# A change to a kernel

A Trainium2 kernel in raw Bass. Each change is traced through the code before it is run; then its result is given, and at the end why.

## The inputs

From the reference program:

~~~python
kernel_name = 'mk_adj_preln_d4_adj_r2_de0d44'
~~~

The reference program's inputs, by name, type and shape:

~~~text
x: float32 [2048, 256]
adj: float32 [2048, 2048]
L0_gnn_weight: float32 [256, 256]
L0_gnn_bias: float32 [256]
L2_gnn_W: float32 [256, 1024]
L2_gnn_a: float32 [4, 512, 1]
L3_gnn_weight: float32 [256, 256]
~~~

## The kernel

This version passes the check below. Parts that the changes do not touch are left out, as marked.

~~~python
from contextlib import ExitStack
import concourse.bass as bass
from concourse import mybir
F32 = mybir.dt.float32
F16 = mybir.dt.float16
ALU = mybir.AluOpType
ACT = mybir.ActivationFunctionType
AX_X = mybir.AxisListType.X
RMAX = bass.bass_isa.ReduceOp.max
P = 128
KB = 1024
ADJ_SCALE = 256.0
H_SCALE = 16.0
W_SCALE = 16.0
P_SCALE = 4096.0
LN_EPS = 1e-5
NORM_EPS = 1e-12
SLOPE = 0.01
def gnn_stack(nc, x_d, adj_d, w0_d, b0_d, w2_d, a2_d, w3_d, out_d):
    N, D = x_d.shape
    NB = N // P
    DC = D // P
    HEADS = a2_d.shape[0]
    HD = HEADS * D
    DE = D + 1
    DS = D + 2
    QB = 4
    NQ = NB // QB
    HALF = N // 2
    HBK = NB // 2
    TG = 4
    x_rows = x_d.rearrange("(t p) d -> p t d", p=P)
    out_rows = out_d.rearrange("(t p) d -> t p d", p=P)
    adj_rows = adj_d.rearrange("(t p) n -> t p n", p=P)
    at_dram = nc.dram_tensor("adj_t_parts", (NB, P, 2 * N), F16, kind="Internal").ap()
    e_dram = nc.dram_tensor("exp_adj_t", (NB, NB, P, P), F32, kind="Internal").ap()
    u_dram = nc.dram_tensor("u_rows", (NB, HEADS, P), F32, kind="Internal").ap()
    with ExitStack() as ctx:
        def sb(name, shape, dt):
            return ctx.enter_context(nc.sbuf_tensor(name, shape, dt))
        def sem(name):
            return ctx.enter_context(nc.semaphore(name))
        x = sb("x", [P, NB, D], F32)
        ident = sb("ident", [P, P], F32)
        ident16 = sb("ident16", [P, P], F16)
        ones16 = sb("ones16", [P, P], F16)
        row_pair = sb("row_pair", [P, 2, D], F32)
        bias = row_pair[:, 0, :]
        bw_t = sb("bw_t", [P, DC, D], F16)
        neg_half = sb("neg_half", [P, NB], F32)
        stats = sb("stats", [P, NB, 6], F32)
        mean_var = sb("mean_var", [P, NB, 2], F32)
        var_eps = sb("var_eps", [P, NB], F32)
        rstd = sb("rstd", [P, NB], F32)
        deg = sb("deg", [P, NB], F32)
        dinv = sb("dinv", [P, NB], F32)
        dinv_in = sb("dinv_in", [P, NB], F32)
        dinv_out = sb("dinv_out", [P, NB], F32)
        wa_hi = sb("wa_hi", [P, DC, 2 * HEADS], F16)
# ... lines 60 to 72 left out
        ARENA = 184 * KB + 512
        arena = sb("arena", [P, ARENA // 4], F32)
        def view(off, shape, dt):
            size = 4 if dt == F32 else 2
            n = 1
            for s in shape:
                n *= s
            words = (n * size + 3) // 4
            v = arena[:, off // 4:off // 4 + words]
            if dt == F16:
                v = v.bitcast(F16)
            if len(shape) == 1:
                return v
            names = " ".join("abcd"[:len(shape)])
            return v.rearrange(f"p ({names}) -> p {names}", **{"abcd"[k]: s for k, s in enumerate(shape)})
        nat = view(0, [NB, 2, NB, P], F16)
        G0 = 128 * KB
        g_hi = view(G0, [NB, D], F16)
        g_lo = view(G0 + 8 * KB, [NB, D], F16)
        w0_f = view(G0, [DC, D], F32)
        w0_hi = view(G0 + 2 * KB, [DC, D], F16)
        w0_lo = view(G0 + 3 * KB, [DC, D], F16)
        w3_f = view(G0 + 4 * KB, [DC, D], F32)
        w3_s = view(G0 + 6 * KB, [DC, D], F16)
        hrelu = view(G0 + 8 * KB, [2, D], F32)
        hn_hi = view(G0 + 10 * KB, [2, D], F16)
        hn_lo = view(G0 + 11 * KB, [2, D], F16)
        h0_t = view(G0 + 12 * KB, [2, 2 * DC, P], F16)
        H1 = 144 * KB
        hw = view(H1, [NB, D], F32)
        h1_hi = view(H1, [NB, DS], F16)
        h1_lo = view(H1 + NB * DS * 2, [NB, D], F16)
        STG = 162 * KB
        stage = view(STG, [4, HALF], F32)
        LN = 178 * KB
        ln_relu = view(LN, [2, D], F32)
        nat_max = view(LN + 2 * KB, [N], F16)
        JUNK = 12
        junk = view(LN, [JUNK, P], F32)
        HT = HEADS * NB * DS * 2
        H2T = 2 * HT + 48 * KB
        at = view(0, [2, 2, NB, P], F16)
# ... lines 115 to 126 left out
        PR = 2 * HT
# ... lines 128 to 130 left out
        U = PR + 16 * KB
# ... lines 132 to 140 left out
        up_t = view(RING3 + 32 * KB, [P], F32)
        e_in = view(RING3 + 40 * KB, [NB, QB * P], F32)
        EARLY = 4
        ps = ctx.enter_context(nc.psum_tensor("ps", [P, 8, 512], F32))
        def ps16(bank):
            return ps[:, bank, :].bitcast(F16)
        x_in = sem("x_in")
        w0_in = sem("w0_in")
        w2_in = sem("w2_in")
        consts = sem("consts")
        ident_zero = sem("ident_zero")
        half_in = [sem(f"half_in{k}") for k in range(4)]
        nat_hi_done = sem("nat_hi_done")
        nat_lo_done = sem("nat_lo_done")
        deg_done = sem("deg_done")
# ... lines 156 to 158 left out
        dv = sem("dv")
        stats_done = sem("stats_done")
        rstd_done = sem("rstd_done")
        w3_signed = sem("w3_signed")
        w3_t_ps = sem("w3_t_ps")
        w3_t_done = sem("w3_t_done")
        w0_hi_done = sem("w0_hi_done")
        w0_lo_done = sem("w0_lo_done")
        relu0 = sem("relu0")
        h0_hi_done = sem("h0_hi_done")
        h0_lo_done = sem("h0_lo_done")
        h0_t_ps = sem("h0_t_ps")
        h0_t_done = sem("h0_t_done")
        hw_ps = sem("hw_ps")
        hw_done = sem("hw_done")
        deg_copied = sem("deg_copied")
        dinv_done = sem("dinv_done")
        dinv_scaled = sem("dinv_scaled")
        g_hi_done = sem("g_hi_done")
        g_lo_done = sem("g_lo_done")
        y_ps = sem("y_ps")
# ... lines 180 to 245 left out
        block = ctx.enter_context(nc.Block())
        @block.sync
        def _(sp):
            sp.dma_start(x[:, :, :], x_rows).then_inc(x_in, 16)
            sp.dma_start(w0_f, w0_d.rearrange("(c p) d -> p c d", p=P)).then_inc(w0_in, 16)
            sp.dma_start(w3_f, w3_d.rearrange("(c p) d -> p c d", p=P)).then_inc(w0_in, 16)
            sp.dma_start(bias, b0_d.partition_broadcast(P)).then_inc(w0_in, 16)
            def load_pass1(i, first):
                for b in range(2):
                    for s in range(2):
                        k = 2 * b + s
                        if not first:
                            sp.wait_ge(nat_lo_done, 4 * i + k - 3)
                        sp.dma_start(stage[:, k, :], adj_rows[2 * i + b][:, s * HALF:(s + 1) * HALF]
                                     ).then_inc(half_in[k], 16)
            load_pass1(0, True)
            with nc.sync.Fori(1, NB // 2) as i:
                load_pass1(i, False)
            def load_pass2(i, b, first):
                for s in range(2):
                    k = 2 * b + s
                    if first:
                        sp.wait_ge(nat_lo_done, 4 * (NB // 2 - 1) + k + 1)
                    else:
                        sp.wait_ge(t_ps, 2 * (4 * (i - 1) + k) + 2)
                    sp.dma_start(stage[:, k, :], adj_rows[2 * i + b][:, s * HALF:(s + 1) * HALF]
                                 ).then_inc(half_in[k], 16)
            def store_block(i, b):
                sp.wait_ge(at_lo_done, 4 * (2 * i + b) + 4)
# ... lines 275 to 279 left out
            for b in range(2):
                load_pass2(0, b, True)
            sp.wait_ge(y_ps, 10)
            sp.wait_ge(amax_part, 1)
            sp.dma_start(w2_f, w2_d.rearrange("(c p) m -> p c m", p=P)).then_inc(w2_in, 16)
# ... lines 285 to 320 left out
            def store_out(i, k):
                sp.wait_ge(o_done, 4 * i + k + 1)
                sp.dma_start(out_rows[4 * i + k], x[:, 4 * i + k, :]).then_inc(out_sent, 16)
# ... lines 324 to 333 left out
        def _(pool):
            nc.gpsimd.memset(ident[:, :], 0.0).then_inc(ident_zero, 1)
            nc.gpsimd.memset(ones16[:, :], 1.0).then_inc(consts, 1)
            nc.gpsimd.memset(neg_half[:, :], -0.5).then_inc(consts, 1)
            pool.wait_ge(ident_zero, 1)
            nc.gpsimd.affine_select(out=ident[:, :], in_=ident[:, :], compare_op=ALU.not_equal, fill=1.0,
                                    base=0, pattern=[[-1, P]], channel_multiplier=1).then_inc(ident_zero, 1)
            pool.wait_ge(ident_zero, 2)
            nc.gpsimd.tensor_copy(ident16[:, :], ident[:, :]).then_inc(consts, 1)
            pool.wait_ge(consts, 3)
            pool.wait_ge(stats_done, 1)
            nc.gpsimd.tensor_tensor(rstd[:, :], var_eps[:, :], neg_half[:, :], ALU.pow).then_inc(rstd_done, 1)
            pool.wait_ge(deg_copied, 1)
            nc.gpsimd.tensor_tensor(dinv[:, :], deg[:, :], neg_half[:, :], ALU.pow).then_inc(dinv_done, 1)
            for half in range(2):
                with nc.gpsimd.Fori(half * HBK, (half + 1) * HBK) as i:
                    pool.wait_ge(ve1, i + 1)
                    nc.gpsimd.tensor_tensor(rstd[:, bass.ds(i, 1)], var_eps[:, bass.ds(i, 1)],
                                            neg_half[:, 0:1], ALU.pow).then_inc(rs1, 1)
                if half == 0:
                    pool.wait_ge(amax_part, 1)
                    nc.gpsimd.partition_all_reduce(amax[:, 1:2], amax[:, 0:1], P, RMAX).then_inc(amax_all, 1)
            with nc.gpsimd.Fori(0, NB // 2) as i:
                for b in range(2):
                    pool.wait_ge(n_done, 2 * i + b + 1)
                    nc.gpsimd.tensor_tensor(row_n[:, b, 1:2], row_n[:, b, 0:1], neg_half[:, 0:1],
                                            ALU.pow).then_inc(c_done, 1)
                    pool.wait_ge(ve2, 2 * i + b + 1)
                    nc.gpsimd.tensor_tensor(row_n[:, b, 7:8], row_n[:, b, 6:7], neg_half[:, 0:1],
                                            ALU.pow).then_inc(rs2, 1)
            pool.wait_ge(dmax_part, 1)
            nc.gpsimd.partition_all_reduce(dmax[:, 1, :], dmax[:, 0, :], P, RMAX).then_inc(dmax_all, 1)
            for group in range(NQ * HEADS - 1):
                q = group // HEADS
                pool.wait_ge(head_scaled, (group + 1) * QB)
                nc.gpsimd.dma_start(x[:, QB * q:QB * (q + 1), :], head_out[:, :, :], accum_op=ALU.add
                                    ).then_inc(head_added, 16)
        @block.tensor
        def _(pe):
            mm = nc.tensor.matmul
            pe.wait_ge(consts, 3)
            pe.wait_ge(w3_signed, 1)
            for c in range(DC):
                for oc in range(DC):
                    ins = nc.tensor.transpose(ps16(0)[:, (c * DC + oc) * P:(c * DC + oc + 1) * P],
                                              w3_s[:, oc, c * P:(c + 1) * P], ident16[:, :])
            ins.then_inc(w3_t_ps, 1)
            def degrees(j, first, last):
                pe.wait_ge(nat_lo_done, 2 * j + 2)
                for q in range(4):
                    for part in range(2):
                        ins = mm(ps[:, 4 + q, :].rearrange("p (a n) -> p a n", a=4), ones16[:, :],
                                 nat[:, 4 * q:4 * q + 4, part, j, :],
                                 start=(first and part == 0), stop=(last and part == 1))
                return ins
            def h0_transposes(t, b):
                pe.wait_ge(h0_lo_done, t + 1)
                pe.wait_ge(h0_hi_done, t + 1)
                for part, src in enumerate((hn_hi, hn_lo)):
                    for c in range(DC):
                        ins = nc.tensor.transpose(ps16(b)[:, (part * DC + c) * P:(part * DC + c + 1) * P],
                                                  src[:, b, c * P:(c + 1) * P], ident16[:, :])
                ins.then_inc(h0_t_ps, 1)
            def h0_products(t, b, first):
                pe.wait_ge(h0_t_done, t + 1)
                if not first:
                    pe.wait_ge(hw_done, t - 1)
                n = 0
                for ha, wb in ((0, w0_hi), (0, w0_lo), (1, w0_hi)):
                    for c in range(DC):
                        ins = mm(ps[:, 2 + b, 0:D], h0_t[:, b, ha * DC + c, :], wb[:, c, :],
                                 start=(n == 0), stop=(n == 5))
                        n += 1
                ins.then_inc(hw_ps, 1)
            pe.wait_ge(w3_t_done, 1)
            pe.wait_ge(w0_lo_done, 1)
            def load_step(i, first, last):
                for b in range(2):
                    t = 2 * i + b
                    if not (last and b == 1):
                        h0_transposes(t + 1, 1 - b)
                    h0_products(t, b, first)
                    if not (first and b == 0):
                        degrees(t - 1, first and b == 1, False)
            h0_transposes(0, 0)
            load_step(0, True, False)
            with nc.tensor.Fori(1, NB // 2 - 1) as i:
                load_step(i, False, False)
            load_step(NB // 2 - 1, False, True)
            degrees(NB - 1, False, True).then_inc(deg_done, 1)
            def layer0(i, first, only=(0, 1)):
                for b in only:
                    ib = 2 * i + b
                    if not first:
                        pe.wait_ge(y_taken, 2 * i + b - 1)
                    for j in range(NB):
                        if first and b == 0:
                            pe.wait_ge(g_lo_done, j + 1)
                        mm(ps[:, 2 + b, 0:D], nat[:, ib, 0, j, :], g_hi[:, j, :], start=(j == 0), stop=False)
                        mm(ps[:, 2 + b, 0:D], nat[:, ib, 0, j, :], g_lo[:, j, :], start=False, stop=False)
                        ins = mm(ps[:, 2 + b, 0:D], nat[:, ib, 1, j, :], g_hi[:, j, :], start=False,
                                 stop=(j == NB - 1))
                    ins.then_inc(y_ps, 1)
            layer0(0, True)
            with nc.tensor.Fori(1, NB // 2 - 1) as i:
                layer0(i, False)
            def transpose_group(i, b, g, first):
                if g % 2 == 0:
                    k = 2 * b + g // 2
                    pe.wait_ge(half_in[k], 16 * (NB // 2) + 16 * (i + 1))
                if not (first and g < 2):
                    n = 4 * (2 * i + b) + g
                    pe.wait_ge(mask_done, n - 1)
                    pe.wait_ge(e_done, n - 1)
                for a in range(TG):
                    jb = TG * g + a
                    ins = nc.tensor.transpose(ps[:, 4 + g % 2, a * P:(a + 1) * P],
                                              stage[:, 2 * b + g // 2, (jb % HBK) * P:(jb % HBK + 1) * P],
                                              ident[:, :])
                ins.then_inc(t_ps, 1)
# ... lines 454 to 581 left out
            def binary_product(q, pair, bank, bat):
                pe.wait_ge(ba_t_done, 2 * q + pair + 1)
                for k in range(2 * DC):
                    ins = mm(ps[:, bank, (k // DC) * D:(k // DC + 1) * D], bat[:, pair, k, :],
                             bw_t[:, k % DC, :], start=(k % DC == 0), stop=(k % DC == DC - 1))
                ins.then_inc(xw_ps, 1)
            def quarter(q, first):
                for head in range(HEADS):
                    head_products(q, head, first)
            for q in range(NQ):
                quarter(q, q == 0)
            def layer3_products(k, blocks):
                for j in blocks:
                    mm(ps[:, k, 0:D], at3[:, k, 0, j, :], xw[:, j, :], start=(j == 0), stop=False)
                    ins = mm(ps[:, k, 0:D], at3[:, k, 1, j, :], xw[:, j, :], start=False, stop=(j == NB - 1))
                return ins
# ... lines 598 to 615 left out
        @block.scalar
        def _(act):
            copy = ACT.Copy
            act.wait_ge(w0_in, 48)
            nc.scalar.activation(w0_hi, w0_f, copy, scale=W_SCALE).then_inc(w0_hi_done, 1)
            act.wait_ge(w3_t_ps, 1)
            nc.scalar.activation(bw_t[:, :, :].rearrange("p c d -> p (c d)"), ps16(0)[:, 0:DC * D], copy
                                 ).then_inc(w3_t_done, 1)
            def adj_high(j, s, k, need):
                act.wait_ge(half_in[k], need)
                nc.scalar.activation(nat[:, s * HBK:(s + 1) * HBK, 0, j, :],
                                     stage[:, k, :].rearrange("p (a n) -> p a n", a=HBK), copy,
                                     scale=ADJ_SCALE).then_inc(nat_hi_done, 1)
            def h0_turned(t, b, first):
                act.wait_ge(h0_t_ps, t + 1)
                if not first:
                    act.wait_ge(hw_ps, t - 1)
                nc.scalar.activation(h0_t[:, b, :, :].rearrange("p a n -> p (a n)"),
                                     ps16(b)[:, 0:2 * DC * P], copy).then_inc(h0_t_done, 1)
            def hw_copy(t, b):
                act.wait_ge(hw_ps, t + 1)
                nc.scalar.activation(hw[:, t, :], ps[:, 2 + b, 0:D], copy,
                                     scale=1.0 / (H_SCALE * W_SCALE)).then_inc(hw_done, 1)
            def load_step(i, first, last):
                for b in range(2):
                    t = 2 * i + b
                    adj_high(t, 0, 2 * b, 16 * (i + 1))
                    adj_high(t, 1, 2 * b + 1, 16 * (i + 1))
                    if not (last and b == 1):
                        h0_turned(t + 1, 1 - b, first and b == 0)
                    if not (first and b == 0):
                        hw_copy(t - 1, 1 - b)
            h0_turned(0, 0, True)
            load_step(0, True, False)
            with nc.scalar.Fori(1, NB // 2 - 1) as i:
                load_step(i, False, False)
            load_step(NB // 2 - 1, False, True)
            hw_copy(NB - 1, 1)
            act.wait_ge(dinv_scaled, 2)
            act.wait_ge(hw_done, NB)
            act.wait_ge(hw_ps, NB)
            for t in range(NB):
                nc.scalar.activation(g_hi[:, t, :], hw[:, t, :], copy,
                                     scale=dinv_in[:, t:t + 1]).then_inc(g_hi_done, 1)
            def h1_high(i, b):
                act.wait_ge(relu1, 2 * i + b + 1)
                act.wait_ge(rs1, 2 * i + b + 1)
                nc.scalar.activation(h1_hi[:, 2 * i + b, 0:D], ln_relu[:, b, :], copy,
                                     scale=rstd[:, bass.ds(2 * i + b, 1)]).then_inc(h1_hi_done, 1)
            with nc.scalar.Fori(0, NB // 2 - 1) as i:
                for b in range(2):
                    h1_high(i, b)
            def adj_t_group(i, b, g, first):
# ... lines 669 to 674 left out
                nc.scalar.activation(at[:, b, 0, TG * g:TG * g + TG, :].rearrange("p j n -> p (j n)"),
                                     ps[:, 4 + g % 2, :], copy, scale=ADJ_SCALE).then_inc(at_hi_done, 1)
                nc.scalar.activation(e_out[:, b, TG * g:TG * g + TG, :].rearrange("p j n -> p (j n)"),
                                     ps[:, 4 + g % 2, :], ACT.Exp, bias=amax[:, 2:3]).then_inc(e_done, 1)
            def h2_high(t, b):
                act.wait_ge(relu2, t + 1)
                act.wait_ge(rs2, t + 1)
                nc.scalar.activation(h2_hi[:, b, :], ln_relu[:, b, :], copy,
                                     scale=row_n[:, b, 7:8]).then_inc(h2_hi_done, 1)
            def h2_turned(t):
                act.wait_ge(h2_t_ps, t + 1)
                nc.scalar.activation(h2_t[:, :, bass.ds(t * P, P)],
                                     ps16(6)[:, 0:2 * DC * P].rearrange("p (a n) -> p a n", a=2 * DC), copy
                                     ).then_inc(h2_t_done, 1)
# ... lines 689 to 750 left out
            def hold(r, k):
                nc.scalar.activation(held_act[:, 2 * r + k:2 * r + k + 1], neg_half[:, 0:1], copy)
# ... lines 753 to 771 left out
            def binary_turned(q, pair, bat, bank=0):
                act.wait_ge(ba_t_ps, 2 * q + pair + 1)
                nc.scalar.activation(bat[:, pair, :, :].rearrange("p k n -> p (k n)"),
                                     ps16(bank + pair)[:, 0:2 * DC * P], copy).then_inc(ba_t_done, 1)
            def binary_out(q, pair, bank=2):
                act.wait_ge(xw_ps, 2 * q + pair + 1)
                nc.scalar.activation(xw[:, QB * q + 2 * pair:QB * q + 2 * pair + 2, :].rearrange("p t d -> p (t d)"),
                                     ps[:, bank + pair, :], copy, scale=1.0 / ADJ_SCALE).then_inc(xw_done, 1)
# ... lines 780 to 814 left out
        def _(dve):
            v = nc.vector
            made = [0]
            def hold(k):
                v.memset(held[:, k:k + 1], 0.0)
            def link(ins):
                made[0] += 1
                ins.then_inc(dv, 1)
                dve.wait_ge(dv, made[0])
            dve.wait_ge(w0_in, 48)
            v.tensor_scalar(w3_s, w3_f, 0.0, None, ALU.is_lt).then_inc(dv, 1)
            made[0] += 1
            dve.wait_ge(dv, made[0])
            v.scalar_tensor_tensor(w3_s, w3_f, 0.0, w3_s, ALU.is_gt, ALU.subtract).then_inc(w3_signed, 1)
            dve.wait_ge(w0_hi_done, 1)
            v.scalar_tensor_tensor(w0_lo, w0_f, W_SCALE, w0_hi, ALU.mult, ALU.subtract).then_inc(w0_lo_done, 1)
            dve.wait_ge(x_in, 16)
            for t in range(NB):
                ins = v.bn_stats(stats[:, t, :], x[:, t, :])
            link(ins)
            for t in range(NB):
                ins = v.bn_aggr(mean_var[:, t, :], stats[:, t, :])
            link(ins)
            v.tensor_scalar(var_eps[:, :], mean_var[:, :, 1], LN_EPS, H_SCALE ** -2, ALU.add, ALU.mult
                            ).then_inc(stats_done, 1)
            def adj_low(j, s, k, n):
                dve.wait_ge(nat_hi_done, n + 1)
                v.scalar_tensor_tensor(nat[:, s * HBK:(s + 1) * HBK, 1, j, :],
                                       stage[:, k, :].rearrange("p (a n) -> p a n", a=HBK), ADJ_SCALE,
                                       nat[:, s * HBK:(s + 1) * HBK, 0, j, :], ALU.mult, ALU.subtract
                                       ).then_inc(nat_lo_done, 1)
            def relu_shift(t, b):
                v.tensor_scalar(hrelu[:, b, :], x[:, t, :], mean_var[:, t, 0:1], 0.0, ALU.subtract, ALU.max
                                ).then_inc(relu0, 1)
            def h0_parts(t, b, first):
                dve.wait_ge(relu0, t + 1)
                if not first:
                    dve.wait_ge(h0_t_ps, t - 1)
                v.tensor_scalar(hn_hi[:, b, :], hrelu[:, b, :], rstd[:, bass.ds(t, 1)], None, ALU.mult
                                ).then_inc(h0_hi_done, 1)
                dve.wait_ge(h0_hi_done, t + 1)
                v.scalar_tensor_tensor(hn_lo[:, b, :], hrelu[:, b, :], rstd[:, bass.ds(t, 1)], hn_hi[:, b, :],
                                       ALU.mult, ALU.subtract).then_inc(h0_lo_done, 1)
            def load_step(i, left):
                for b in range(2):
                    t = 2 * i + b
                    adj_low(t, 0, 2 * b, 2 * t)
                    adj_low(t, 1, 2 * b + 1, 2 * t + 1)
                    if left >= 2:
                        h0_parts(t + 2, b, False)
                    if left >= 4:
                        dve.wait_ge(h0_lo_done, t + 3)
                        relu_shift(t + 4, b)
            for b in range(2):
                relu_shift(b, b)
            dve.wait_ge(rstd_done, 1)
            for b in range(2):
                h0_parts(b, b, True)
            dve.wait_ge(h0_lo_done, 2)
            for b in range(2):
                relu_shift(2 + b, b)
            with nc.vector.Fori(0, NB // 2 - 2) as i:
                load_step(i, 4)
            load_step(NB // 2 - 2, 2)
            load_step(NB // 2 - 1, 0)
            dve.wait_ge(deg_done, 1)
            for t in range(NB):
                ins = v.tensor_tensor_reduce(junk[:, t % JUNK, :], ps[:, 4 + t // 4, (t % 4) * P:(t % 4 + 1) * P],
                                             ident[:, :], 1.0, 0.0, ALU.mult, ALU.add, deg[:, t:t + 1])
                if t == JUNK - 1:
                    link(ins)
            ins.then_inc(deg_copied, 1)
            dve.wait_ge(dinv_done, 1)
            v.tensor_scalar(dinv_in[:, :], dinv[:, :], 256.0, None, ALU.mult).then_inc(dinv_scaled, 1)
            v.tensor_scalar(dinv_out[:, :], dinv[:, :], 1.0 / 256.0, None, ALU.mult).then_inc(dinv_scaled, 1)
            dve.wait_ge(dinv_scaled, 2)
            dve.wait_ge(hw_done, NB)
            for t in range(NB):
                dve.wait_ge(g_hi_done, t + 1)
                v.scalar_tensor_tensor(g_lo[:, t, :], hw[:, t, :], dinv_in[:, t:t + 1], g_hi[:, t, :],
                                       ALU.mult, ALU.subtract).then_inc(g_lo_done, 1)
            dve.wait_ge(g_lo_done, NB)
            v.memset(h1_hi[:, :, D:DE], 1.0).then_inc(ones_col, 1)
            v.memset(nat_max, 0.0).then_inc(max_made, 1)
            CHAIN0 = 3
            def h1_low(t, b):
                dve.wait_ge(h1_hi_done, t + 1)
                v.scalar_tensor_tensor(h1_lo[:, t, :], ln_relu[:, b, :], rstd[:, bass.ds(t, 1)],
                                       h1_hi[:, t, 0:D], ALU.mult, ALU.subtract).then_inc(h1_lo_done, 1)
            def layer0(t, b, maxima, first=False):
                if maxima:
                    for m in range(2):
                        dve.wait_ge(max_made, 2 * t + m + 1)
                        v.tensor_tensor(nat_max, nat_max,
                                        nat[:, 2 * t + m, 0, :, :].rearrange("p a n -> p (a n)"), ALU.max
                                        ).then_inc(max_made, 1)
                v.tensor_tensor(x[:, t, :], x[:, t, :], bias, ALU.add).then_inc(dl, 1)
                dve.wait_ge(dl, CHAIN0 * t + 1)
                dve.wait_ge(y_ps, t + 1)
                v.scalar_tensor_tensor(x[:, t, :], ps[:, 2 + b, 0:D], dinv_out[:, bass.ds(t, 1)], x[:, t, :],
                                       ALU.mult, ALU.add).then_inc(y_taken, 1)
                if not first:
                    h1_low(t - 1, 1 - b)
                dve.wait_ge(y_taken, t + 1)
                hold(0 + 2 * (b % 2))
                v.bn_stats(stats[:, b, :], x[:, t, :]).then_inc(dl, 1)
                dve.wait_ge(dl, CHAIN0 * t + 2)
                hold(1 + 2 * (b % 2))
                v.bn_aggr(mean_var[:, b, :], stats[:, b, :]).then_inc(dl, 1)
                dve.wait_ge(dl, CHAIN0 * t + 3)
                v.tensor_scalar(var_eps[:, bass.ds(t, 1)], mean_var[:, b, 1:2], LN_EPS, H_SCALE ** -2,
                                ALU.add, ALU.mult).then_inc(ve1, 1)
                v.tensor_scalar(ln_relu[:, b, :], x[:, t, :], mean_var[:, b, 0:1], 0.0, ALU.subtract,
                                ALU.max).then_inc(relu1, 1)
# ... lines 929 to 968 left out
            def after(t, k, ins):
                ins.then_inc(dm, 1)
                dve.wait_ge(dm, CHAIN1 * t + k)
# ... lines 972 to 1002 left out
            def h2_low(t, b):
                dve.wait_ge(h2_hi_done, t + 1)
                v.scalar_tensor_tensor(h2_lo[:, b, :], ln_relu[:, b, :], row_n[:, b, 7:8], h2_hi[:, b, :],
                                       ALU.mult, ALU.subtract).then_inc(h2_lo_done, 1)
# ... lines 1007 to 1045 left out
            def numerators(q, h, j, step):
                if h == 0 and j % TG == 0:
                    dve.wait_ge(e_loaded[j // TG], 16 * TG * (q + 1))
                v.scalar_tensor_tensor(prob[:, j % 4, :], u_bc[:, h, q * (QB * P):(q + 1) * (QB * P)],
                                       w_j[:, j, h:h + 1], e_in[:, j, :], ALU.max, ALU.mult).then_inc(p_done, 1)
            def low_part(j, step):
                dve.wait_ge(p_hi_done, step + 1)
                v.tensor_tensor(p_lo[:, j % 4, :], prob[:, j % 4, :], p_hi[:, j % 4, :], ALU.subtract
                                ).then_inc(p_lo_done, 1)
# ... lines 1055 to 1107 left out
_INS = ["x", "adj", "L0_gnn_weight", "L0_gnn_bias", "L2_gnn_W", "L2_gnn_a", "L3_gnn_weight"]
_OUT = ((2048, 256), "float32")
def kernel(**inputs):
# ... lines 1111 to 1116 left out
    for name in _INS:
        a = _np.ascontiguousarray(inputs[name])
        arrays[f"in_{name}_dram"] = a
        args.append(nc.dram_tensor(f"in_{name}_dram", a.shape, _mybir.dt.from_np(a.dtype),
                                   kind="ExternalInput").ap())
    args.append(nc.dram_tensor("out_dram", _OUT[0], _mybir.dt.from_np(_np.dtype(_OUT[1])),
# ... lines 1123 to 1127 left out
~~~

## The check

Each version is built for the chip and then run in the instruction-level simulator with its race detector on. The run must end, and the outputs must be finite and agree with the reference within bounds. A version can fail by a data race, a semaphore race, a deadlock, NaN or inf, wrong values, a read of memory that it has not written, or a refusal by the build. The simulator fills memory that was never written with NaN and refuses most reads of bytes that still belong to an earlier tile.

## Change 1, to the kernel above

~~~diff
--- before.py
+++ after.py
@@ -29,6 +29,9 @@
     HALF = N // 2
     HBK = NB // 2
     TG = 4
+    SLOTS = 5
+    HALVES = 2 * NB
+    XP = NB // 4
     x_rows = x_d.rearrange("(t p) d -> p t d", p=P)
     out_rows = out_d.rearrange("(t p) d -> t p d", p=P)
     adj_rows = adj_d.rearrange("(t p) n -> t p n", p=P)
@@ -53,7 +56,8 @@
         var_eps = sb("var_eps", [P, NB], F32)
         rstd = sb("rstd", [P, NB], F32)
         deg = sb("deg", [P, NB], F32)
-        dinv = sb("dinv", [P, NB], F32)
+        neg_shift = sb("neg_shift", [P, NB], F32)
+        zero16 = sb("zero16", [P, NB], F16)
         dinv_in = sb("dinv_in", [P, NB], F32)
         dinv_out = sb("dinv_out", [P, NB], F32)
         wa_hi = sb("wa_hi", [P, DC, 2 * HEADS], F16)
@@ -103,12 +107,10 @@
         h1_hi = view(H1, [NB, DS], F16)
         h1_lo = view(H1 + NB * DS * 2, [NB, D], F16)
         STG = 162 * KB
-        stage = view(STG, [4, HALF], F32)
+        stage = view(STG, [SLOTS, HALF], F32)
         LN = 178 * KB
         ln_relu = view(LN, [2, D], F32)
         nat_max = view(LN + 2 * KB, [N], F16)
-        JUNK = 12
-        junk = view(LN, [JUNK, P], F32)
         HT = HEADS * NB * DS * 2
         H2T = 2 * HT + 48 * KB
         at = view(0, [2, 2, NB, P], F16)
@@ -141,14 +143,19 @@
         up_t = view(RING3 + 32 * KB, [P], F32)
         e_in = view(RING3 + 40 * KB, [NB, QB * P], F32)
         EARLY = 4
+        DINV_PIECES = ((0, 1), (1, 4), (4, 9), (9, NB))
+        def row_slot(t):
+            return SLOTS + (3 * t) // 2
         ps = ctx.enter_context(nc.psum_tensor("ps", [P, 8, 512], F32))
         def ps16(bank):
             return ps[:, bank, :].bitcast(F16)
-        x_in = sem("x_in")
+        x_in = [sem(f"x_in{p}") for p in range(4)]
         w0_in = sem("w0_in")
+        w3_in = sem("w3_in")
         w2_in = sem("w2_in")
         consts = sem("consts")
         ident_zero = sem("ident_zero")
+        slot_in = [sem(f"slot_in{k}") for k in range(SLOTS)]
         half_in = [sem(f"half_in{k}") for k in range(4)]
         nat_hi_done = sem("nat_hi_done")
         nat_lo_done = sem("nat_lo_done")
@@ -171,6 +178,7 @@
         h0_t_done = sem("h0_t_done")
         hw_ps = sem("hw_ps")
         hw_done = sem("hw_done")
+        shift_done = sem("shift_done")
         deg_copied = sem("deg_copied")
         dinv_done = sem("dinv_done")
         dinv_scaled = sem("dinv_scaled")
@@ -246,26 +254,33 @@
         block = ctx.enter_context(nc.Block())
         @block.sync
         def _(sp):
-            sp.dma_start(x[:, :, :], x_rows).then_inc(x_in, 16)
+            def load_half(n):
+                sp.dma_start(stage[:, n % SLOTS, :], adj_rows[n // 2][:, (n % 2) * HALF:(n % 2 + 1) * HALF]
+                             ).then_inc(slot_in[n % SLOTS], 16)
+            def load_x(p):
+                sp.dma_start(x[:, XP * p:XP * p + XP, :], x_rows[:, XP * p:XP * p + XP, :]).then_inc(x_in[p], 16)
+            load_half(0)
+            load_half(1)
+            load_x(0)
+            load_half(2)
             sp.dma_start(w0_f, w0_d.rearrange("(c p) d -> p c d", p=P)).then_inc(w0_in, 16)
-            sp.dma_start(w3_f, w3_d.rearrange("(c p) d -> p c d", p=P)).then_inc(w0_in, 16)
-            sp.dma_start(bias, b0_d.partition_broadcast(P)).then_inc(w0_in, 16)
-            def load_pass1(i, first):
-                for b in range(2):
-                    for s in range(2):
-                        k = 2 * b + s
-                        if not first:
-                            sp.wait_ge(nat_lo_done, 4 * i + k - 3)
-                        sp.dma_start(stage[:, k, :], adj_rows[2 * i + b][:, s * HALF:(s + 1) * HALF]
-                                     ).then_inc(half_in[k], 16)
-            load_pass1(0, True)
-            with nc.sync.Fori(1, NB // 2) as i:
-                load_pass1(i, False)
+            load_half(3)
+            load_x(1)
+            load_half(4)
+            load_x(2)
+            for n in range(SLOTS, HALVES):
+                sp.wait_ge(nat_lo_done, n - SLOTS + 1)
+                load_half(n)
+                if n == SLOTS + 2:
+                    load_x(3)
+                if n == SLOTS + 4:
+                    sp.dma_start(w3_f, w3_d.rearrange("(c p) d -> p c d", p=P)).then_inc(w3_in, 16)
+                    sp.dma_start(bias, b0_d.partition_broadcast(P)).then_inc(w3_in, 16)
             def load_pass2(i, b, first):
                 for s in range(2):
                     k = 2 * b + s
                     if first:
-                        sp.wait_ge(nat_lo_done, 4 * (NB // 2 - 1) + k + 1)
+                        sp.wait_ge(nat_lo_done, HALVES)
                     else:
                         sp.wait_ge(t_ps, 2 * (4 * (i - 1) + k) + 2)
                     sp.dma_start(stage[:, k, :], adj_rows[2 * i + b][:, s * HALF:(s + 1) * HALF]
@@ -340,11 +355,16 @@
                                     base=0, pattern=[[-1, P]], channel_multiplier=1).then_inc(ident_zero, 1)
             pool.wait_ge(ident_zero, 2)
             nc.gpsimd.tensor_copy(ident16[:, :], ident[:, :]).then_inc(consts, 1)
-            pool.wait_ge(consts, 3)
-            pool.wait_ge(stats_done, 1)
-            nc.gpsimd.tensor_tensor(rstd[:, :], var_eps[:, :], neg_half[:, :], ALU.pow).then_inc(rstd_done, 1)
+            nc.gpsimd.memset(zero16[:, :], 0.0).then_inc(consts, 1)
+            pool.wait_ge(consts, 4)
+            for p in range(4):
+                pool.wait_ge(stats_done, p + 1)
+                nc.gpsimd.tensor_tensor(rstd[:, XP * p:XP * p + XP], var_eps[:, XP * p:XP * p + XP],
+                                        neg_half[:, XP * p:XP * p + XP], ALU.pow).then_inc(rstd_done, 1)
             pool.wait_ge(deg_copied, 1)
-            nc.gpsimd.tensor_tensor(dinv[:, :], deg[:, :], neg_half[:, :], ALU.pow).then_inc(dinv_done, 1)
+            for lo, hi in DINV_PIECES:
+                nc.gpsimd.tensor_tensor(dinv_in[:, lo:hi], deg[:, lo:hi], neg_half[:, lo:hi], ALU.pow
+                                        ).then_inc(dinv_done, 1)
             for half in range(2):
                 with nc.gpsimd.Fori(half * HBK, (half + 1) * HBK) as i:
                     pool.wait_ge(ve1, i + 1)
@@ -371,32 +391,39 @@
         @block.tensor
         def _(pe):
             mm = nc.tensor.matmul
-            pe.wait_ge(consts, 3)
-            pe.wait_ge(w3_signed, 1)
-            for c in range(DC):
-                for oc in range(DC):
-                    ins = nc.tensor.transpose(ps16(0)[:, (c * DC + oc) * P:(c * DC + oc + 1) * P],
-                                              w3_s[:, oc, c * P:(c + 1) * P], ident16[:, :])
-            ins.then_inc(w3_t_ps, 1)
-            def degrees(j, first, last):
-                pe.wait_ge(nat_lo_done, 2 * j + 2)
-                for q in range(4):
+            pe.wait_ge(consts, 4)
+            def turn_w3():
+                pe.wait_ge(w3_signed, 1)
+                for c in range(DC):
+                    for oc in range(DC):
+                        ins = nc.tensor.transpose(ps16(5)[:, (c * DC + oc) * P:(c * DC + oc + 1) * P],
+                                                  w3_s[:, oc, c * P:(c + 1) * P], ident16[:, :])
+                ins.then_inc(w3_t_ps, 1)
+            def degrees(n):
+                j, s = n // 2, n % 2
+                pe.wait_ge(nat_lo_done, n + 1)
+                for a in range(s * HBK, (s + 1) * HBK):
                     for part in range(2):
-                        ins = mm(ps[:, 4 + q, :].rearrange("p (a n) -> p a n", a=4), ones16[:, :],
-                                 nat[:, 4 * q:4 * q + 4, part, j, :],
-                                 start=(first and part == 0), stop=(last and part == 1))
+                        ins = mm(ps[:, 4, a:a + 1], nat[:, a, part, j, :], ones16[:, 0:1], start=False,
+                                 stop=(j == NB - 1 and part == 1), skip_group_check=True)
                 return ins
-            def h0_transposes(t, b):
+            def h0_transposes(t):
+                b = t % 2
                 pe.wait_ge(h0_lo_done, t + 1)
                 pe.wait_ge(h0_hi_done, t + 1)
+                if t >= 2:
+                    pe.wait_ge(h0_t_done, t - 1)
                 for part, src in enumerate((hn_hi, hn_lo)):
                     for c in range(DC):
                         ins = nc.tensor.transpose(ps16(b)[:, (part * DC + c) * P:(part * DC + c + 1) * P],
                                                   src[:, b, c * P:(c + 1) * P], ident16[:, :])
                 ins.then_inc(h0_t_ps, 1)
-            def h0_products(t, b, first):
+            def h0_products(t):
+                b = t % 2
                 pe.wait_ge(h0_t_done, t + 1)
-                if not first:
+                if t == 0:
+                    pe.wait_ge(w0_lo_done, 1)
+                if t >= 2:
                     pe.wait_ge(hw_done, t - 1)
                 n = 0
                 for ha, wb in ((0, w0_hi), (0, w0_lo), (1, w0_hi)):
@@ -405,42 +432,45 @@
                                  start=(n == 0), stop=(n == 5))
                         n += 1
                 ins.then_inc(hw_ps, 1)
-            pe.wait_ge(w3_t_done, 1)
-            pe.wait_ge(w0_lo_done, 1)
-            def load_step(i, first, last):
-                for b in range(2):
-                    t = 2 * i + b
-                    if not (last and b == 1):
-                        h0_transposes(t + 1, 1 - b)
-                    h0_products(t, b, first)
-                    if not (first and b == 0):
-                        degrees(t - 1, first and b == 1, False)
-            h0_transposes(0, 0)
-            load_step(0, True, False)
-            with nc.tensor.Fori(1, NB // 2 - 1) as i:
-                load_step(i, False, False)
-            load_step(NB // 2 - 1, False, True)
-            degrees(NB - 1, False, True).then_inc(deg_done, 1)
+            mm(ps[:, 4, 0:NB], ones16[:, :], zero16[:, :], start=True, stop=False, skip_group_check=True)
+            for n in range(HALVES):
+                ins = degrees(n)
+                for t in range(NB):
+                    if row_slot(t) == n:
+                        h0_transposes(t)
+                    if row_slot(t) + 1 == n:
+                        h0_products(t)
+                if n == SLOTS + 12:
+                    turn_w3()
+            ins.then_inc(deg_done, 1)
+            for k in range(10):
+                mm(ps[:, 5, :], ones16[:, :], nat[:, 0, 0, 0:4, :], start=True, stop=True)
             def layer0(i, first, only=(0, 1)):
                 for b in only:
                     ib = 2 * i + b
                     if not first:
                         pe.wait_ge(y_taken, 2 * i + b - 1)
                     for j in range(NB):
-                        if first and b == 0:
-                            pe.wait_ge(g_lo_done, j + 1)
                         mm(ps[:, 2 + b, 0:D], nat[:, ib, 0, j, :], g_hi[:, j, :], start=(j == 0), stop=False)
                         mm(ps[:, 2 + b, 0:D], nat[:, ib, 0, j, :], g_lo[:, j, :], start=False, stop=False)
                         ins = mm(ps[:, 2 + b, 0:D], nat[:, ib, 1, j, :], g_hi[:, j, :], start=False,
                                  stop=(j == NB - 1))
                     ins.then_inc(y_ps, 1)
-            layer0(0, True)
+            for j in range(NB):
+                pe.wait_ge(g_lo_done, j + 1)
+                s, e = (j == 0), (j == NB - 1)
+                for b in range(2):
+                    mm(ps[:, 2 + b, 0:D], nat[:, b, 0, j, :], g_hi[:, j, :], start=s, stop=False)
+                    mm(ps[:, 2 + b, 0:D], nat[:, b, 0, j, :], g_lo[:, j, :], start=False, stop=False)
+                    ins = mm(ps[:, 2 + b, 0:D], nat[:, b, 1, j, :], g_hi[:, j, :], start=False, stop=e)
+                    if e:
+                        ins.then_inc(y_ps, 1)
             with nc.tensor.Fori(1, NB // 2 - 1) as i:
                 layer0(i, False)
             def transpose_group(i, b, g, first):
                 if g % 2 == 0:
                     k = 2 * b + g // 2
-                    pe.wait_ge(half_in[k], 16 * (NB // 2) + 16 * (i + 1))
+                    pe.wait_ge(half_in[k], 16 * (i + 1))
                 if not (first and g < 2):
                     n = 4 * (2 * i + b) + g
                     pe.wait_ge(mask_done, n - 1)
@@ -616,45 +646,52 @@
         @block.scalar
         def _(act):
             copy = ACT.Copy
-            act.wait_ge(w0_in, 48)
-            nc.scalar.activation(w0_hi, w0_f, copy, scale=W_SCALE).then_inc(w0_hi_done, 1)
-            act.wait_ge(w3_t_ps, 1)
-            nc.scalar.activation(bw_t[:, :, :].rearrange("p c d -> p (c d)"), ps16(0)[:, 0:DC * D], copy
-                                 ).then_inc(w3_t_done, 1)
-            def adj_high(j, s, k, need):
-                act.wait_ge(half_in[k], need)
+            def adj_high(n):
+                j, s = n // 2, n % 2
+                act.wait_ge(slot_in[n % SLOTS], 16 * (n // SLOTS + 1))
                 nc.scalar.activation(nat[:, s * HBK:(s + 1) * HBK, 0, j, :],
-                                     stage[:, k, :].rearrange("p (a n) -> p a n", a=HBK), copy,
+                                     stage[:, n % SLOTS, :].rearrange("p (a n) -> p a n", a=HBK), copy,
                                      scale=ADJ_SCALE).then_inc(nat_hi_done, 1)
-            def h0_turned(t, b, first):
+            def h0_relu(t):
+                if t % XP == 0:
+                    act.wait_ge(shift_done, t // XP + 1)
+                    act.wait_ge(rstd_done, t // XP + 1)
+                if t >= 2:
+                    act.wait_ge(h0_lo_done, t - 1)
+                nc.scalar.activation(hrelu[:, t % 2, :], x[:, t, :], ACT.Relu, bias=neg_shift[:, t:t + 1],
+                                     scale=rstd[:, t:t + 1]).then_inc(relu0, 1)
+            def h0_turned(t):
                 act.wait_ge(h0_t_ps, t + 1)
-                if not first:
+                if t >= 2:
                     act.wait_ge(hw_ps, t - 1)
-                nc.scalar.activation(h0_t[:, b, :, :].rearrange("p a n -> p (a n)"),
-                                     ps16(b)[:, 0:2 * DC * P], copy).then_inc(h0_t_done, 1)
-            def hw_copy(t, b):
+                nc.scalar.activation(h0_t[:, t % 2, :, :].rearrange("p a n -> p (a n)"),
+                                     ps16(t % 2)[:, 0:2 * DC * P], copy).then_inc(h0_t_done, 1)
+            def hw_copy(t):
                 act.wait_ge(hw_ps, t + 1)
-                nc.scalar.activation(hw[:, t, :], ps[:, 2 + b, 0:D], copy,
+                nc.scalar.activation(hw[:, t, :], ps[:, 2 + t % 2, 0:D], copy,
                                      scale=1.0 / (H_SCALE * W_SCALE)).then_inc(hw_done, 1)
-            def load_step(i, first, last):
-                for b in range(2):
-                    t = 2 * i + b
-                    adj_high(t, 0, 2 * b, 16 * (i + 1))
-                    adj_high(t, 1, 2 * b + 1, 16 * (i + 1))
-                    if not (last and b == 1):
-                        h0_turned(t + 1, 1 - b, first and b == 0)
-                    if not (first and b == 0):
-                        hw_copy(t - 1, 1 - b)
-            h0_turned(0, 0, True)
-            load_step(0, True, False)
-            with nc.scalar.Fori(1, NB // 2 - 1) as i:
-                load_step(i, False, False)
-            load_step(NB // 2 - 1, False, True)
-            hw_copy(NB - 1, 1)
-            act.wait_ge(dinv_scaled, 2)
+            for n in range(HALVES):
+                adj_high(n)
+                if n == 2:
+                    act.wait_ge(w0_in, 16)
+                    nc.scalar.activation(w0_hi, w0_f, copy, scale=W_SCALE).then_inc(w0_hi_done, 1)
+                for t in range(NB):
+                    if row_slot(t) + 2 == n:
+                        hw_copy(t)
+                    if row_slot(t) + 1 == n:
+                        h0_turned(t)
+                    if row_slot(t) - 1 == n:
+                        h0_relu(t)
+                if n == SLOTS + 14:
+                    act.wait_ge(w3_t_ps, 1)
+                    nc.scalar.activation(bw_t[:, :, :].rearrange("p c d -> p (c d)"), ps16(5)[:, 0:DC * D], copy
+                                         ).then_inc(w3_t_done, 1)
             act.wait_ge(hw_done, NB)
             act.wait_ge(hw_ps, NB)
             for t in range(NB):
+                for piece, (lo, hi) in enumerate(DINV_PIECES):
+                    if t == lo:
+                        act.wait_ge(dinv_done, piece + 1)
                 nc.scalar.activation(g_hi[:, t, :], hw[:, t, :], copy,
                                      scale=dinv_in[:, t:t + 1]).then_inc(g_hi_done, 1)
             def h1_high(i, b):
@@ -821,78 +858,65 @@
                 made[0] += 1
                 ins.then_inc(dv, 1)
                 dve.wait_ge(dv, made[0])
-            dve.wait_ge(w0_in, 48)
-            v.tensor_scalar(w3_s, w3_f, 0.0, None, ALU.is_lt).then_inc(dv, 1)
-            made[0] += 1
-            dve.wait_ge(dv, made[0])
-            v.scalar_tensor_tensor(w3_s, w3_f, 0.0, w3_s, ALU.is_gt, ALU.subtract).then_inc(w3_signed, 1)
-            dve.wait_ge(w0_hi_done, 1)
-            v.scalar_tensor_tensor(w0_lo, w0_f, W_SCALE, w0_hi, ALU.mult, ALU.subtract).then_inc(w0_lo_done, 1)
-            dve.wait_ge(x_in, 16)
-            for t in range(NB):
-                ins = v.bn_stats(stats[:, t, :], x[:, t, :])
-            link(ins)
-            for t in range(NB):
-                ins = v.bn_aggr(mean_var[:, t, :], stats[:, t, :])
-            link(ins)
-            v.tensor_scalar(var_eps[:, :], mean_var[:, :, 1], LN_EPS, H_SCALE ** -2, ALU.add, ALU.mult
-                            ).then_inc(stats_done, 1)
-            def adj_low(j, s, k, n):
+            def sign_w3():
+                dve.wait_ge(w3_in, 32)
+                link(v.tensor_scalar(w3_s, w3_f, 0.0, None, ALU.is_lt))
+                v.scalar_tensor_tensor(w3_s, w3_f, 0.0, w3_s, ALU.is_gt, ALU.subtract).then_inc(w3_signed, 1)
+            def x_stats(p):
+                dve.wait_ge(x_in[p], 16)
+                for t in range(XP * p, XP * p + XP):
+                    ins = v.bn_stats(stats[:, t, :], x[:, t, :])
+                link(ins)
+                for t in range(XP * p, XP * p + XP):
+                    ins = v.bn_aggr(mean_var[:, t, :], stats[:, t, :])
+                link(ins)
+                v.tensor_scalar(var_eps[:, XP * p:XP * p + XP], mean_var[:, XP * p:XP * p + XP, 1], LN_EPS,
+                                H_SCALE ** -2, ALU.add, ALU.mult).then_inc(stats_done, 1)
+            def x_shift(p):
+                dve.wait_ge(rstd_done, p + 1)
+                v.scalar_tensor_tensor(neg_shift[:, XP * p:XP * p + XP], mean_var[:, XP * p:XP * p + XP, 0], -1.0,
+                                       rstd[:, XP * p:XP * p + XP], ALU.mult, ALU.mult).then_inc(shift_done, 1)
+            def adj_low(n):
+                j, s = n // 2, n % 2
                 dve.wait_ge(nat_hi_done, n + 1)
                 v.scalar_tensor_tensor(nat[:, s * HBK:(s + 1) * HBK, 1, j, :],
-                                       stage[:, k, :].rearrange("p (a n) -> p a n", a=HBK), ADJ_SCALE,
+                                       stage[:, n % SLOTS, :].rearrange("p (a n) -> p a n", a=HBK), ADJ_SCALE,
                                        nat[:, s * HBK:(s + 1) * HBK, 0, j, :], ALU.mult, ALU.subtract
                                        ).then_inc(nat_lo_done, 1)
-            def relu_shift(t, b):
-                v.tensor_scalar(hrelu[:, b, :], x[:, t, :], mean_var[:, t, 0:1], 0.0, ALU.subtract, ALU.max
-                                ).then_inc(relu0, 1)
-            def h0_parts(t, b, first):
+            def h0_parts(t):
+                b = t % 2
                 dve.wait_ge(relu0, t + 1)
-                if not first:
+                if t >= 2:
                     dve.wait_ge(h0_t_ps, t - 1)
-                v.tensor_scalar(hn_hi[:, b, :], hrelu[:, b, :], rstd[:, bass.ds(t, 1)], None, ALU.mult
-                                ).then_inc(h0_hi_done, 1)
+                v.tensor_copy(hn_hi[:, b, :], hrelu[:, b, :]).then_inc(h0_hi_done, 1)
                 dve.wait_ge(h0_hi_done, t + 1)
-                v.scalar_tensor_tensor(hn_lo[:, b, :], hrelu[:, b, :], rstd[:, bass.ds(t, 1)], hn_hi[:, b, :],
-                                       ALU.mult, ALU.subtract).then_inc(h0_lo_done, 1)
-            def load_step(i, left):
-                for b in range(2):
-                    t = 2 * i + b
-                    adj_low(t, 0, 2 * b, 2 * t)
-                    adj_low(t, 1, 2 * b + 1, 2 * t + 1)
-                    if left >= 2:
-                        h0_parts(t + 2, b, False)
-                    if left >= 4:
-                        dve.wait_ge(h0_lo_done, t + 3)
-                        relu_shift(t + 4, b)
-            for b in range(2):
-                relu_shift(b, b)
-            dve.wait_ge(rstd_done, 1)
-            for b in range(2):
-                h0_parts(b, b, True)
-            dve.wait_ge(h0_lo_done, 2)
-            for b in range(2):
-                relu_shift(2 + b, b)
-            with nc.vector.Fori(0, NB // 2 - 2) as i:
-                load_step(i, 4)
-            load_step(NB // 2 - 2, 2)
-            load_step(NB // 2 - 1, 0)
+                v.tensor_tensor(hn_lo[:, b, :], hrelu[:, b, :], hn_hi[:, b, :], ALU.subtract
+                                ).then_inc(h0_lo_done, 1)
+            for n in range(HALVES):
+                adj_low(n)
+                if n in (1, 3, 6, 10):
+                    x_stats((1, 3, 6, 10).index(n))
+                if n in (3, 5, 8, 12):
+                    x_shift((3, 5, 8, 12).index(n))
+                if n == 4:
+                    dve.wait_ge(w0_hi_done, 1)
+                    v.scalar_tensor_tensor(w0_lo, w0_f, W_SCALE, w0_hi, ALU.mult, ALU.subtract
+                                           ).then_inc(w0_lo_done, 1)
+                if n == SLOTS + 11:
+                    sign_w3()
+                for t in range(NB):
+                    if row_slot(t) == n:
+                        h0_parts(t)
             dve.wait_ge(deg_done, 1)
-            for t in range(NB):
-                ins = v.tensor_tensor_reduce(junk[:, t % JUNK, :], ps[:, 4 + t // 4, (t % 4) * P:(t % 4 + 1) * P],
-                                             ident[:, :], 1.0, 0.0, ALU.mult, ALU.add, deg[:, t:t + 1])
-                if t == JUNK - 1:
-                    link(ins)
-            ins.then_inc(deg_copied, 1)
-            dve.wait_ge(dinv_done, 1)
-            v.tensor_scalar(dinv_in[:, :], dinv[:, :], 256.0, None, ALU.mult).then_inc(dinv_scaled, 1)
-            v.tensor_scalar(dinv_out[:, :], dinv[:, :], 1.0 / 256.0, None, ALU.mult).then_inc(dinv_scaled, 1)
-            dve.wait_ge(dinv_scaled, 2)
+            v.tensor_scalar(deg[:, :], ps[:, 4, 0:NB], 2.0 ** -16, None, ALU.mult).then_inc(deg_copied, 1)
             dve.wait_ge(hw_done, NB)
             for t in range(NB):
                 dve.wait_ge(g_hi_done, t + 1)
                 v.scalar_tensor_tensor(g_lo[:, t, :], hw[:, t, :], dinv_in[:, t:t + 1], g_hi[:, t, :],
                                        ALU.mult, ALU.subtract).then_inc(g_lo_done, 1)
+            dve.wait_ge(dinv_done, len(DINV_PIECES))
+            v.tensor_scalar(dinv_out[:, :], dinv_in[:, :], 2.0 ** -16, None, ALU.mult).then_inc(dinv_scaled, 1)
+            dve.wait_ge(dinv_scaled, 1)
             dve.wait_ge(g_lo_done, NB)
             v.memset(h1_hi[:, :, D:DE], 1.0).then_inc(ones_col, 1)
             v.memset(nat_max, 0.0).then_inc(max_made, 1)
~~~

### Trace

1. Hunks in order.
 - Constants: `SLOTS = 5`, `HALVES = 2 * NB` = 32, `XP` = 4.
 - `dinv` goes; `neg_shift` and `zero16` come.
 - `stage` grows to 5 slots; `junk` goes. `DINV_PIECES` and `row_slot` come.
 - Semaphores: `x_in` becomes four; `w3_in`, five `slot_in` and `shift_done` are new.
 - SP: interleaved unrolled loads over `slot_in`; pass 2 restarts `half_in` from zero.
 - Pool: `zero16`, rstd in four pieces, dinv in four pieces written to `dinv_in`.
 - PE: degrees as one-column products in bank 4, w3 turned in bank 5, ten extra products into bank 5, first layer-0 pair interleaved over banks 2 and 3.
 - ACT: relu moves here; unrolled loop. DVE: matching loop, new degree scaling.

2. Arena bytes. `stage` is 5 × 4 KiB from 162 KiB, so it ends at 182 KiB. Slot 4 covers 178–182 KiB, on top of `ln_relu` (178–180) and half of `nat_max` (180–184). Can slot 4 still be live at `v.memset(nat_max, 0.0)`? Its last half is n = 29. DVE reaches the memset after `dve.wait_ge(deg_done, 1)`, and PE signals that after `pe.wait_ge(nat_lo_done, n + 1)` with n = 31. ACT's read of slot 4 precedes `adj_low(29)` through `nat_hi_done`. Later writers of `ln_relu` are behind the same point on DVE.

3. Slot reuse. Load n waits `nat_lo_done >= n - 4`: load 5 waits 1, load 18 waits 14, load 31 waits 27. Each value means that half n-5 was read by both ACT and DVE. `slot_in[n % 5]` has one DMA in flight, and the thresholds are 16, 32, up to 16·(31//5+1) = 112 for slot 1, loaded by n = 1, 6, …, 31: seven loads. The count matches. The Trainium skill warns that two DMAs in flight on one semaphore can meet a wait early. `w3_in` carries two, but its only printed wait is 32, the full total. `x_in[p]` carries one each.

4. Pass 2 waits `nat_lo_done >= 32` before refilling slots 0–3. `half_in[k]` is no longer raised in pass 1, and `transpose_group` now waits `16 * (i + 1)`, consistent with that.

5. Degrees in value. The old product put column sums on every partition and took the diagonal. The new one has stationary `nat[:, a, part, j, :]` and one moving ones column, giving out[n] = sum over p of nat[p, a, j, n] in column a. Same sum, ×256. Then `deg` = 256·d·2^-16 = d/256, its power -0.5 is 16·d^-0.5, and the old `dinv_in` was 256·(256d)^-0.5 = 16·d^-0.5. `dinv_out` = 16·2^-16 = 1/4096, equal to the old 1/16/256. The scales agree.

6. Accumulation bits. Does a column lose its partial sum? `mm(ps[:, 4, 0:NB], ones16, zero16, start=True…)` clears the bank and sets the bits of columns 0–15 with zeros. Every later write to bank 4 before the read has `start=False`, so each adds. Other starts are in banks 0, 1, 2, 3 and 5. The skill confines the clearing to the written bank. `zero16` is made before `consts` reaches 4, which PE waits for.

7. Row pipeline. `row_slot` gives 5, 6, 8, 9, 11, …, 26, 27. First row: ACT relu(0) at n=4 waits shift 1 and rstd 1; DVE makes the statistics at n=1 and the shift at n=3. DVE `h0_parts(0)` at n=5, PE transposes at 5, ACT turned(0) at 6, PE products at 6, `hw_copy(0)` at 7. On PE at n=6, `h0_products(0)` waits `h0_t_done` 1, which ACT gives after `adj_high(6)`; half 6 needs only nat_lo 2. No cycle. `w0_lo_done` comes from DVE n=4.

8. Middle and last. Row 8: relu at ACT 16 needs shift 3 (DVE n=8), parts at 17, products at 18, copy at 19. Row 12's relu at 22 needs shift 4 from DVE n=12; `x_stats(3)` at n=10 needs `load_x(3)`, issued after load 7. Row 15: relu 26, parts 27, turned and products 28, copy 29, inside 32 halves. W3: DMA at SP n=9 (nat_lo 5), signs at DVE 16, PE 17, ACT 19. None of these depends on a later half.

9. Double buffers. `hrelu[t%2]` waits `h0_lo_done >= t-1`, row t-2 read in both parts. `hn_hi` and `hn_lo` wait `h0_t_ps >= t-1`. Banks 0/1 wait `h0_t_done >= t-1`. `h0_t` waits `hw_ps >= t-1`. Banks 2/3 wait `hw_done >= t-1`. Every count is that of row t-2.

10. The removed `pe.wait_ge(w3_t_done, 1)`. Do the ten products into bank 5 race ACT's read at n=19? They follow `degrees(31)`, which needs `nat_lo_done` 32, hence `nat_hi_done` 32, from ACT instructions after the bw_t copy on a strict FIFO. That orders bank 5 and also `bw_t` for its later PE reader. DVE reads bank 4 meanwhile, a different bank.

11. Those products have out `ps[:, 5, :]` as [128, 512] and moving `nat[:, 0, 0, 0:4, :]` as [128, 4, 128]. Would the build object to differing ranks? The old degree product rearranged its output to match. Element counts agree at 512, fp32 fills exactly one bank, and the streamed order is the same. No printed line shows a rank check; the Trainium skill does not say. This stays a small risk. The data is never used: a later transpose overwrites bank 5.

12. Relu value: relu(rstd·x − mean·rstd) equals rstd·relu(x − mean), as rstd is positive. `neg_shift` is mean·(-1)·rstd, signed by `shift_done`. x is covered, since `shift_done` follows `x_in[p]`. DVE's later `x += bias` follows relu0 16; bias is covered by `w3_in` 32.

13. Alias of g. `g_hi` (128–136 KiB) covers w0, w3_f and w3_s: ACT waits `hw_ps` 16, and it waited `w3_t_ps`, so PE and DVE readers are done. `g_lo` (136–144) covers hrelu, hn and h0_t: DVE waits `hw_done` 16. `dinv_in` pieces reach ACT by `dinv_done` 1–4 at t = 0, 1, 4, 9; DVE gets them through `g_hi_done`.

14. First layer-0 pair. Banks 2 and 3 start at j=0 after `g_lo_done` 1, itself after `hw_done` 16. The j=15 products signal `y_ps` 1 for bank 2, then 2 for bank 3, matching DVE's t+1. The first `transpose_group` writes bank 4 after DVE's degree read, ordered by `g_lo_done`.

15. Ten added semaphores; SBUF grows by `zero16` alone, 32 bytes. Left-out parts (such as `adj_t_group`, `layer1`, `kernel`) could name `dinv` or `junk`; nothing printed does.

16. No printed fault remains. The riskiest new access is the unguarded write of bank 5 by the ten products, closed by `pe.wait_ge(nat_lo_done, n + 1)` at n = 31 through ACT's queue. The operand shape in step 11 is the residual doubt. The forecast is a pass.

Verdict before the run: it passes the check (chance of passing: 83 in 100).

### Result

The version passed the check. It also gave the right result on a Trainium2 chip.

## Why change 1 passed

A near version deadlocked:

~~~text
DeadlockException: Deadlock detected!
simulate(): machine quiescent with 49 timeline(s) still parked — deadlock:
  core 0 I-10750: parked on SemWait { wait: SyncWait { sync_type: semaphore, id: 157, ant_name: Some("t_ps"), wait_mode: sem_ge_reg, wait_value: None, wait_reg: Some("SP_tmp_141") }, receive_overhead_ns: 0 }
  core 0 I-10776: parked on SemWait { wait: SyncWait { sync_type: semaphore, id: 148, ant_name: Some("ve1"), wait_mode: sem_ge_reg, wait_value: None, wait_reg: Some("Pool_tmp_495") }, receive_overhead_ns: 8 }
[cut]
~~~

From that version to this one:

~~~diff
--- before.py
+++ after.py
@@ -471,5 +471,5 @@
                 if g % 2 == 0:
                     k = 2 * b + g // 2
-                    pe.wait_ge(half_in[k], 16 * (NB // 2) + 16 * (i + 1))
+                    pe.wait_ge(half_in[k], 16 * (i + 1))
                 if not (first and g < 2):
                     n = 4 * (2 * i + b) + g
~~~

The easiest place to break was the split of one semaphore's two uses. Pass 1 now raises `slot_in`, so `half_in` starts pass 2 at 0. The line that keeps it right is `pe.wait_ge(half_in[k], 16 * (i + 1))`: the first fill of half k brings 16 and the first trip waits for 16.

The near version kept `16 * (NB // 2) + 16 * (i + 1)`. With NB = 16 that is 128 + 16 = 144 on the first trip. Only one fill per k can arrive before a refill needs `t_ps`, since `load_pass2` then does `sp.wait_ge(t_ps, 2 * (4 * (i - 1) + k) + 2)`. The semaphore stays at 16, PE never transposes, and `t_ps` never rises. The message shows a wait on `t_ps` in `SP_tmp_141`. The Pool wait on `ve1` is likely downstream: DVE raises it in layer 0, whose later rows need PE products. PE's own entry is not in the printed part.

The rule comes from the code: a wait threshold must count only the increments its semaphore still receives. The old offset was right in the passing kernel before, where eight pass-1 loads gave each `half_in[k]` 128.

The slot refills hold as well: `sp.wait_ge(nat_lo_done, n - SLOTS + 1)` waits until half n − 5 has been read by both engines.

The trace in hindsight. Step 4 decided the point that the near version shows: `half_in[k]` "is no longer raised in pass 1", and the wait is `16 * (i + 1)`. It gave no numbers; they are 16 against 16, where the old wait asks 144. Steps 3, 7, 8 and 9 recount correctly: seven loads on slot 1 give 112, and row 15 is copied at n = 29. Step 16 called the bank 5 write the riskiest access, while the near failure lay in the `half_in` count. The result settles the doubt of step 11: the build accepts `ps[:, 5, :]` with `nat[:, 0, 0, 0:4, :]`. It also settles step 15's left-out lines as far as stale names such as `dinv` go. The chip result is reported apart from the simulator pass.

To carry over. When a change moves one phase's increments to a new semaphore, recompute each later threshold on the old one from zero, and compare it with the increments that can arrive before the producer itself waits on that consumer.
